# A change to a kernel

A Trainium2 kernel in raw Bass. Each change is traced through the code before it is run; then its result is given, and at the end why.

## The inputs

From the reference program:

~~~python
kernel_name = 'mk_recurrent_d1_jaxref_r4_d7a39b'
~~~

The reference program's inputs, by name, type and shape:

~~~text
L0_attn_hidden_states: float32 [4, 1024, 512]
L0_attn_w_qkvz: float32 [6144, 512]
L0_attn_w_ba: float32 [32, 512]
L0_attn_conv_w: float32 [4096, 4]
L0_attn_dt_bias: float32 [16]
L0_attn_A_log: float32 [16]
L0_attn_norm_weight: float32 [128]
L0_attn_w_out: float32 [512, 2048]
L0_ffn_w_router: float32 [512]
L0_ffn_b_router: float32 []
L0_ffn_norm1_w: float32 [512]
L0_ffn_wv: float32 [512, 512]
L0_ffn_bv: float32 [512]
L0_ffn_wo: float32 [512, 512]
L0_ffn_norm2_w: float32 [512]
L0_ffn_w_gate: float32 [512, 1408]
L0_ffn_w_up: float32 [512, 1408]
L0_ffn_w_down: float32 [1408, 512]
~~~

## The kernel

This version passes the check below. Parts that the changes do not touch are left out, as marked.

~~~python
from contextlib import ExitStack
import numpy as np
import concourse.bass as bass
from concourse import mybir
ALU = mybir.AluOpType
ACT = mybir.ActivationFunctionType
F32 = mybir.dt.float32
F16 = mybir.dt.float16
P = 128
BATCH, T, D = 4, 1024, 512
KT = D // P
FF = 1408
FT = FF // P
NUM_K, NUM_V, TAPS = 8, 16, 4
REP = NUM_V // NUM_K
GROUPS = 2
GK, GV = NUM_K // GROUPS, NUM_V // GROUPS
ROWS_K = 2 * P + 2 * REP * P
GROWS = GK * ROWS_K
HALO = TAPS - 1
PADT = T + HALO
TILE = 256
# ... lines 23 to 28 stand in the diff
BODY_TILES = 2
BODY_CHUNKS = BODY_TILES * CPT
UNITS = BODY_CHUNKS * NB
LEVELS = 7
HALVES = 2
HALF = HEADS // HALVES
PIPE = 3
SCALED = 64.0
HANDOVER, SLACK = 0.1, 0.2
LN_EPS = 1e-5
RMS_EPS = 1e-6
L2_EPS = 1e-6
SCALE = float(P) ** -0.5
C_ID, C_GT, C_ONE, C_LE = range(4)
N_CONST = 4
M_LT, M_LE, M_ID, M_NEG, M_L0T, M_L = 0, 2, 4, 5, 6, 7
N_MASK = M_L + LEVELS
def constants():
    r = np.arange(P)
    c, m = np.zeros((P, N_CONST, P), np.float32), np.zeros((P, N_MASK, P), np.float16)
    c[:, C_ID] = m[:, M_ID] = np.eye(P)
    m[:, M_NEG] = -SCALED * np.eye(P)
    c[:, C_GT] = r[:, None] > r[None, :]
    c[:, C_LE] = r[:, None] <= r[None, :]
    c[:, C_ONE] = 1.0
    for i in range(KPB):
        m[:, M_LT + i] = SCALED * (r[:, None] < r[None, :])
        m[:, M_LE + i] = r[:, None] <= r[None, :]
    for lv in range(LEVELS):
        s = 1 << lv
        a, b = r[:, None] // s, r[None, :] // s
        off = (a // 2 == b // 2) & (a % 2 == 1) & (b % 2 == 0)
        m[:, M_L + lv] = (np.eye(P) - off) / SCALED
    m[:, M_L0T] = m[:, M_L].T
# ... lines 63 to 73 stand in the diff
        wg_sb, wu_sb = sb("wg_sb", [P, KT, FF]), sb("wu_sb", [P, KT, FF])
        wd_sb = sb("wd_sb", [P, FT, D])
# ... lines 76 to 98 stand in the diff
        first, last = s[names[0]].num, s[names[-1]].num
        with nc.Block() as block:
            @block.sync
            def _(sp):
                kp = lambda a: a.rearrange("(k p) n -> p k n", p=P)
                loads = [(ident[:], cst[:, C_ID, :]), (ones[:], cst[:, C_ONE, :]), (wv_sb[:], kp(wv)), (wo_sb[:], kp(wo)), (wg_sb[:], kp(w_gate)), (wu_sb[:], kp(w_up)),
                         (wd_sb[:], kp(w_down)), (wr_sb[:], w_router.partition_broadcast(P)), (br_sb[:], b_router.partition_broadcast(P)),
                         (n1_sb[:], norm1_w), (n2_sb[:], norm2_w), (bv_sb[:], bv)]
                for dst, src in loads:
                    sp.dma_start(dst, src).then_inc(w_in, 16)
                sp.wait_ge(z_set, 1)
                n = 0
                for b in range(BATCH):
                    sp.dma_start(xt_d[:, :, b * PADT:b * PADT + HALO], zero[:, 0:KT * HALO].rearrange("p (k c) -> p k c", k=KT)).then_inc(z_out, 16)
                    n += 1
                for k in range(KT):
# ... lines 115 to 294 stand in the diff
    free, end, order = {}, {}, []
    at, behind = [0] * len(streams), [0.0] * len(streams)
    while len(order) < sum(map(len, streams)):
        could = []
        for i, stream in enumerate(streams):
            if at[i] < len(stream):
                after = needs(stream[at[i]])
                if all(a in end for a in after):
                    engine = length(stream[at[i]])[0][0]
                    could.append((max([free.get(engine, 0.0), behind[i]] + [end[a] for a in after]), i))
        first = min(could)[0]
        when, i = min((c for c in could if c[0] <= first + slack), key=lambda c: c[1])
        step = streams[i][at[i]]
        for engine, time in length(step):
            when = max(when, free.get(engine, 0.0)) + time
            free[engine] = when
# ... lines 311 to 313 left out
        at[i] += 1
        order.append(step)
    return order
def merged(*lists):
    at = [((i + 0.5) / len(steps), n, step) for n, steps in enumerate(lists) for i, step in enumerate(steps)]
    return [step for _, _, step in sorted(at, key=lambda x: x[:2])]
def attention(nc, bank, x, cst, masks, w_qkvz, w_ba, conv_w, dt_bias, a_log, norm_weight, w_out, xt_d, g_d, part_d, out):
    with ExitStack() as ctx:
        def sb(name, shape, dtype=F32):
            return ctx.enter_context(nc.sbuf_tensor(name, shape, dtype))
        def sem(name):
            return ctx.enter_context(nc.semaphore(name))
        con, mask = sb("con", [P, N_CONST, P]), sb("mask", [P, N_MASK, P], F16)
        ident, le, gt, ones = (con[:, i, :] for i in (C_ID, C_LE, C_GT, C_ONE))
        wt = sb("wt", [P, KT, GROWS])
        wba = sb("wba", [P, KT, 4 * GK])
        wot = sb("wot", [P, GV, D])
# ... lines 331 to 333 left out
        mhalf = sb("mhalf2", [P, 16])
# ... lines 335 to 349 left out
        xrow, grow, prow = sb("xrow", [P, D]), sb("grow", [P, D]), sb("prow", [P, D])
        pout, yout = sb("pout", [P, D]), sb("yout", [P, D])
        gm, kqm, gam = sb("gm", [P, HEADS, P]), sb("kqm", [P, 2 * KPB, P]), sb("gam", [P, HEADS, P])
        ltm, pt = sb("ltm", [P, HEADS, P]), sb("pt", [P, PIPE, HEADS, P])
        lth, ltl = sb("lth", [P, 2, HEADS, P], F16), sb("ltl", [P, 2, HEADS, P], F16)
        xyinv, winv = sb("xyinv", [P, HALVES, 2, HALF, P], F16), sb("winv", [P, HALVES, HALF, P], F16)
        errh, errl, cor1, cor2 = (sb(n, [P, HEADS, P], F16) for n in ("errh", "errl", "cor1", "cor2"))
# ... lines 357 to 359 left out
        osq = sb("osq", [P, HEADS, P], F16)
        state = sb("state", [P, GV, P])
        ssq, rms = sb("ssq2", [P, HEADS]), sb("rms", [P, HEADS])
        b_p, b_o, b_tr, b_a, b_i0, b_i1, b_s0, b_s1 = bank
        c_in, c_set = sem("c_in"), sem("c_set")
        names = [
            "wrow0_in", "wrow1_in", "wtr_ps", "wtr_sb", "small_in", "nega",
            "x_in", "pj_ps", "pj_sb", "cv1", "cv2", "cv3", "cv", "silu", "sq_sb", "ss_ps", "ss_sb", "rn_sb",
            "tr_ps", "ktok_sb", "kt_sb", "v_sb", "gt_sb", "gt_exp",
# ... lines 369 to 380 left out
        with nc.Block() as block:
# ... lines 382 to 388 left out
            def _(dve):
                dve.memset(mhalf[:], -0.5).then_inc(c_set, 1)
                dve.wait_ge(c_set, 1)
        def load_weights(g):
            stage = [xnt[:].rearrange("p h c -> p (h c)"), ktok[:].rearrange("p a b h c -> p (a b h c)")[:, 0:GV * P]]
            loads = [("in", r) for r in range(GROWS // P)] + [("out", r) for r in range(D // P)] + [("ba", 0)]
            steps = [(n, kind, r, part) for n, (kind, r) in enumerate(loads) for part in range(GV // 4 if kind == "out" else 1)]
            last_of = {n: i for i, (n, _, _, _) in enumerate(steps)}
            with nc.Block() as block:
                @block.sync
                def _(sp):
                    for n, (kind, r) in enumerate(loads):
                        if n >= 2:
                            sp.wait_ge(s["wtr_ps"], last_of[n - 2] + 1)
                        if kind == "in":
                            sp.dma_start(stage[n % 2][:, 0:D], w_qkvz[bass.ds(g * GROWS + r * P, P), :]).then_inc(s[f"wrow{n % 2}_in"], 16)
                        elif kind == "out":
                            sp.dma_start(stage[n % 2], w_out[r * P:(r + 1) * P, bass.ds(g * (GV * P), GV * P)]).then_inc(s[f"wrow{n % 2}_in"], 16)
                        else:
                            sp.dma_start(stage[n % 2][0:4 * GK, 0:D], w_ba[bass.ds(g * (4 * GK), 4 * GK), :]).then_inc(s[f"wrow{n % 2}_in"], 16)
                    spans = [(0, GK, NUM_K * P, GK * P), (GK, 2 * GK, 0, GK * P), (2 * GK, 4 * GK, 2 * NUM_K * P, GV * P)]
                    for lo, hi, base, width in spans:
                        sp.dma_start(taps[:, lo:hi, :], conv_w[bass.ds(g * width + base, width), :].rearrange("(h p) t -> p h t", p=P)).then_inc(s["small_in"], 16)
                    sp.dma_start(dtb[:], dt_bias[bass.ds(g * GV, GV)].partition_broadcast(P)).then_inc(s["small_in"], 16)
                    sp.dma_start(neg_a[:], a_log[bass.ds(g * GV, GV)].partition_broadcast(P)).then_inc(s["small_in"], 16)
                    sp.wait_ge(s["small_in"], 80)
                @block.tensor
                def _(pe):
                    for i, (n, kind, r, part) in enumerate(steps):
# ... lines 418 to 420 left out
                        rows = 4 * GK if kind == "ba" else P
                        for k in range(4):
                            c = (part * 4 + k) * P
                            t = pe.transpose(bank[i % 2][:, k * P:k * P + rows], stage[n % 2][0:rows, c:c + P], ident[0:rows, 0:rows])
                        t.then_inc(s["wtr_ps"], 1)
                @block.vector
                def _(dve):
                    for i, (n, kind, r, part) in enumerate(steps):
                        dve.wait_ge(s["wtr_ps"], i + 1)
                        src = bank[i % 2][:].rearrange("p (k c) -> p k c", k=4)
# ... lines 431 to 458 left out
        def pe_product(pe, q, i, k):
            kind, h = prods[i]
            n = q * NP + i
            if k == 0:
                if i == 0:
                    pe.wait_ge(s["x_in"], 16 * (q + 1))
# ... lines 465 to 470 left out
            elif kind == "z":
                cc, m = divmod(h, NB)
                w = wt[:, k, :].rearrange("p (h c) -> p h c", h=GK)[:, m * KPB:(m + 1) * KPB, 2 * P + REP * P:ROWS_K]
                j = pe.matmul(b_p[:], xtile[:, k, HALO + cc * P:HALO + (cc + 1) * P], w, **st)
            else:
                j = pe.matmul(b_p[:, 0:4 * GK], xtile[:, k, HALO + h * P:HALO + (h + 1) * P], wba[:, k, :], **st)
            if k == KT - 1:
                j.then_inc(s["pj_ps"], 1)
        def act_product(act, q, par, i):
# ... lines 480 to 482 left out
            if kind in "kqv":
# ... lines 484 to 486 left out
                act.activation(raw[:, f % 2, :], b_p[:, 0:WIN], ACT.Copy).then_inc(s["pj_sb"], 1)
            elif kind == "z":
# ... lines 489 to 491 left out
                act.activation(zs[:, par, cc, m * HEADS:(m + 1) * HEADS, :], b_p[:].rearrange("p (h c) -> p h c", h=HEADS), ACT.Silu).then_inc(s["pj_sb"], 1)
            else:
                act.activation(ba[:, h].rearrange("p k s r -> p (k s r)"), b_p[:, 0:4 * GK], ACT.Copy).then_inc(s["pj_sb"], 1)
        def dve_conv(dve, q, par, i, tap):
# ... lines 496 to 499 left out
            if tap:
                dve.wait_ge(s[done[tap - 1]], n + 1)
                dve.scalar_tensor_tensor(out=acc, in0=src, scalar=taps[:, i, tap:tap + 1], in1=acc, op0=ALU.mult, op1=ALU.add).then_inc(s[done[tap]], 1)
                return
            if q and h == 0:
                if kind == "k":
                    dve.wait_ge(s["sq_sb"], 2 * q - 1)
# ... lines 507 to 514 left out
        def act_silu(act, q, par, j):
            a, upto = ((kraw[:], GK), (qt[:, par], 2 * GK), (vraw[:, 0:HEADS], 2 * GK + HEADS), (vraw[:, HEADS:GV], NF))[j]
            act.wait_ge(s["cv"], q * NF + upto)
            act.activation(a, a, ACT.Silu).then_inc(s["silu"], 1)
        def pool_squares(pool, q, par, j):
            pool.wait_ge(s["silu"], q * N_SILU + j + 1)
            if q or j:
                pool.wait_ge(s["ss_ps"], 2 * q + j)
            a = qt[:, par] if j else kraw[:]
            pool.tensor_tensor(sq[:], a, a, ALU.mult).then_inc(s["sq_sb"], 1)
        def pe_squares(pe, q, j):
            pe.wait_ge(s["sq_sb"], 2 * q + j + 1)
            if j:
                pe.wait_ge(s["ss_sb"], 2 * q + j)
            elif q:
                pe.wait_ge(s["v_sb"], q * UPT)
            for cc in range(CPT):
                for h in range(GK):
                    m = pe.matmul(b_tr[:, cc * GK + h:cc * GK + h + 1], sq[:, h, cc * P:(cc + 1) * P], ones[:, 0:1], start=True, stop=True)
            m.then_inc(s["ss_ps"], 1)
        def dve_squares(dve, q, par, j):
            dve.wait_ge(s["ss_ps"], 2 * q + j + 1)
            dve.tensor_scalar(rn[:, par, :, j * GK:(j + 1) * GK], b_tr[:, 0:CPT * GK].rearrange("p (c h) -> p c h", c=CPT), L2_EPS, None, ALU.add).then_inc(s["ss_sb"], 1)
        def pool_norms(pool, q, par, j):
            pool.wait_ge(s["ss_sb"], 2 * q + j + 1)
            r = rn[:, par, :, j * GK:(j + 1) * GK]
            pool.tensor_tensor(r, r, mhalf[:, 0:CPT * GK].rearrange("p (c h) -> p c h", c=CPT), ALU.pow).then_inc(s["rn_sb"], 1)
# ... lines 542 to 545 left out
        def pe_keys(pe, q, par, cc):
# ... lines 547 to 550 left out
            for h in range(GK):
                t = pe.transpose(b_tr[:, h * P:(h + 1) * P], kraw[:, h, cc * P:(cc + 1) * P], ident)
            t.then_inc(s["tr_ps"], 1)
            pe.wait_ge(s["ktok_sb"], q * CPT + cc + 1)
            for h in range(GK):
                t = pe.transpose(b_tr[:, h * P:(h + 1) * P], ktok[:, par, cc, h, :], ident)
            t.then_inc(s["tr_ps"], 1)
        def dve_keys(dve, q, par, cc):
# ... lines 559 to 562 left out
            dve.tensor_tensor(ktok[:, par, cc], b_tr[:].rearrange("p (h c) -> p h c", h=GK),
                              rn[:, par, cc, 0:GK].unsqueeze(2).broadcast_to([P, GK, P]), ALU.mult).then_inc(s["ktok_sb"], 1)
        def act_keys(act, q, par, cc):
# ... lines 566 to 568 left out
            act.activation(kt[:, par, :, cc * P:(cc + 1) * P], b_tr[:].rearrange("p (h c) -> p h c", h=GK), ACT.Copy).then_inc(s["kt_sb"], 1)
        def pe_values(pe, q, m, cc):
# ... lines 571 to 573 left out
            else:
                pe.wait_ge(s["v_sb"], q * UPT + m * CPT + cc)
            for h in range(HEADS):
                t = pe.transpose(b_tr[:, h * P:(h + 1) * P], vraw[:, m * HEADS + h, cc * P:(cc + 1) * P], ident)
            t.then_inc(s["tr_ps"], 1)
        def act_values(act, q, par, m, cc):
# ... lines 580 to 582 left out
            act.activation(vtok[:, par, cc, m * HEADS:(m + 1) * HEADS, :], b_tr[:].rearrange("p (h c) -> p h c", h=HEADS), ACT.Copy).then_inc(s["v_sb"], 1)
# ... lines 584 to 587 left out
        def dve_gates(dve, q, par, part):
# ... lines 589 to 594 left out
            per_head = lambda a: a.unsqueeze(1).broadcast_to([P, CPT, GV])
            if part == 0:
                dve.wait_ge(s["pj_sb"], q * NP + BA_DONE)
                link(dve.tensor_scalar(by_key(bneg[:]), ba[:, :, :, 0, :], -1.0, 85.0, ALU.mult, ALU.min))
                for r in range(CPT):
                    ins = dve.tensor_tensor(ypos[:, r, :].rearrange("p (k r) -> p k r", r=REP), ba[:, r, :, 1, :], dtb[:].rearrange("p (k r) -> p k r", r=REP), ALU.add)
# ... lines 601 to 608 left out
            link(dve.tensor_scalar(bneg[:], bneg[:], 1.0, None, ALU.add))
            link(dve.reciprocal(bt, bneg[:]))
            link(dve.tensor_scalar(ratio[:], yneg[:], 2.0, None, ALU.add))
# ... lines 612 to 615 left out
            for i in range(SERIES - 2, 0, -1):
                link(dve.scalar_tensor_tensor(out=gd, in0=gd, scalar=1.0 / (2 * i + 1), in1=ratio2[:], op0=ALU.add, op1=ALU.mult))
# ... lines 618 to 674 left out
        def load_tile(sp, q, column):
            if q:
                sp.wait_ge(s["pj_ps"], q * NP)
            sp.dma_start(xtile[:], xt_d[:, :, bass.ds(column, WIN)]).then_inc(s["x_in"], 16)
# ... lines 679 to 694 left out
        def act_gate(act, c):
            act.wait_ge(s["gc_ps"], c + 1)
            if c >= 2:
                act.wait_ge(s["s_sb"], NB * (c - 1))
                act.wait_ge(s["gs_sb"], 3 * (c - 1))
            act.activation(gex[:, c % 2].rearrange("p a h -> p (a h)"), b_a[:, 0:3 * GV], ACT.Exp).then_inc(s["gc_sb"], 1)
        def dve_gate(dve, c):
# ... lines 702 to 711 left out
            dve.tensor_tensor(gamq[:, p].rearrange("p (k r) -> p k r", r=REP), gex[:, p, 0].rearrange("p (k r) -> p k r", r=REP),
                              rn[:, par, cc, GK:2 * GK].unsqueeze(2).broadcast_to([P, GK, REP]), ALU.mult).then_inc(s["gs_sb"], 1)
            dve.tensor_tensor(bend[:, p], gex[:, p, 1], beta[:, par, cc], ALU.mult).then_inc(s["gs_sb"], 1)
        def pool_decay(pool, n):
# ... lines 716 to 720 left out
            pool.tensor_tensor(gm[:], le.unsqueeze(1).broadcast_to([P, HEADS, P]),
                               gdec[:, par, cc, unit_heads(m)].unsqueeze(2).broadcast_to([P, HEADS, P]), ALU.mult).then_inc(s["gm_sb"], 1)
# ... lines 723 to 769 left out
        def pool_matrices(pool, n):
            pool.wait_ge(s["lt_sb"], n + 1)
            pool.tensor_tensor(ltm[:], ltm[:], mask[:, M_NEG, :].unsqueeze(1).broadcast_to([P, HEADS, P]), ALU.subtract).then_inc(s["lti_sb"], 1)
# ... lines 773 to 776 left out
            pool.tensor_tensor(ltl[:, n % 2], ltm[:], lth[:, n % 2], ALU.subtract).then_inc(s["ltl_sb"], 1)
        def act_matrices(act, n):
# ... lines 779 to 784 left out
            act.activation(lth[:, n % 2], ltm[:], ACT.Copy).then_inc(s["lth_sb"], 1)
# ... lines 786 to 836 left out
        def act_merge(act, n, j, lv):
            act.wait_ge(s[f"xy_ps{j}"], at_merge(n, lv))
            act.activation(xyinv[:, j].rearrange("p a h c -> p (a h c)"), b_inv[j][:], ACT.Copy).then_inc(s[f"xy_sb{j}"], 1)
# ... lines 840 to 845 left out
        def act_error(act, n, j):
# ... lines 847 to 850 left out
            act.activation(errh[:, half_heads(j)], pair(left(j)), ACT.Copy).then_inc(s[f"eh_sb{j}"], 1)
        def dve_error(dve, n, j):
# ... lines 853 to 855 left out
            dve.tensor_tensor(errl[:, half_heads(j)], pair(left(j)), errh[:, half_heads(j)], ALU.subtract).then_inc(s[f"el_sb{j}"], 1)
# ... lines 857 to 860 left out
        def act_first(act, n, j):
# ... lines 862 to 865 left out
            act.activation(cor1[:, half_heads(j)], pair(right(j)), ACT.Copy, scale=-1.0 / SCALED).then_inc(s[f"c1_sb{j}"], 1)
# ... lines 867 to 869 left out
        def dve_second(dve, n, j):
# ... lines 871 to 873 left out
            dve.scalar_tensor_tensor(out=cor2[:, half_heads(j)], in0=pair(left(j)), scalar=-1.0 / SCALED, in1=cor1[:, half_heads(j)],
                                     op0=ALU.mult, op1=ALU.add).then_inc(s[f"c2_sb{j}"], 1)
# ... lines 876 to 881 left out
        def act_third(act, n, j):
# ... lines 883 to 885 left out
            act.activation(yfin[:, n % 2, half_heads(j)], pair(right(j)), ACT.Copy, scale=-1.0 / SCALED).then_inc(s[f"yf_sb{j}"], 1)
# ... lines 887 to 894 left out
        def dve_recall(dve, n):
# ... lines 896 to 900 left out
            if par:
                dve.wait_ge(s["v_sb"], par * UPT)
# ... lines 903 to 933 left out
        def act_eps(act, n):
            act.wait_ge(s["e_ps"], n + 1)
            act.activation(reps[:], quad(b_s0), ACT.Copy).then_inc(s["e_sb"], 1)
# ... lines 937 to 981 left out
        def pool_rms(pool, n):
            pool.wait_ge(s["sn_sb"], n + 1)
            if n:
                pool.wait_ge(s["xn_sb"], n)
            pool.tensor_scalar(rms[:], ssq[:], 1.0 / P, RMS_EPS, ALU.mult, ALU.add).then_inc(s["rm1_sb"], 1)
            pool.wait_ge(s["rm1_sb"], n + 1)
            pool.tensor_tensor(rms[:], rms[:], mhalf[:, 0:HEADS], ALU.pow).then_inc(s["rm_sb"], 1)
            pool.wait_ge(s["rm_sb"], n + 1)
            pool.tensor_tensor(tq[:, n % 2], tq[:, n % 2], rms[:].unsqueeze(2).broadcast_to([P, HEADS, P]), ALU.mult).then_inc(s["xn_sb"], 1)
# ... lines 991 to 999 left out
        def act_turn(act, n):
# ... lines 1001 to 1004 left out
            act.activation(xnt[:, unit_heads(m)], quad(b_o), ACT.Identity, scale=nw[:, 0:1]).then_inc(s["xt_sb"], 1)
# ... lines 1006 to 1011 left out
        def dve_out(dve, c):
# ... lines 1013 to 1017 left out
            dve.tensor_tensor(pout[:], b_o[:], prow[:], ALU.add).then_inc(s["po_sb"], 1)
        def pool_out(pool, c):
# ... lines 1020 to 1024 left out
            pool.tensor_tensor(yout[:], yout[:], xrow[:], ALU.add).then_inc(s["yo_sb"], 1)
        def store(sp, c, row):
            sp.dma_start(part_d[bass.ds(row + c * P, P), :], pout[:]).then_inc(s["stored"], 16)
            sp.dma_start(out[bass.ds(row + c * P, P), :], yout[:]).then_inc(s["stored"], 16)
# ... lines 1029 to 1112 left out
            "core": [step for n in units for step in core_steps(n)], "out": [step for n in units for step in out_steps(n)],
# ... lines 1114 to 1118 left out
        with nc.Fori(0, GROUPS) as g:
# ... lines 1120 to 1141 left out
            with nc.Fori(0, BATCH) as b:
# ... lines 1143 to 1148 left out
                with nc.Fori(0, T // (BODY_TILES * TILE)) as half:
                    row = b * T + half * (BODY_TILES * TILE)
                    with nc.Block() as block:
                        @block.sync
                        def _(sp):
                            load_tile(sp, 0, b * PADT + half * (BODY_TILES * TILE) + TILE)
                            for c in range(BODY_CHUNKS):
                                if c:
                                    sp.wait_ge(s["yo_sb"], c)
                                for dst, src in ((prow, part_d), (grow, g_d), (xrow, x)):
                                    sp.dma_start(dst[:], src[bass.ds(row + c * P, P), :]).then_inc(s["rows_in"], 16)
# ... lines 1160 to 1275 left out
def program(nc, x, cst, masks, w_qkvz, w_ba, conv_w, dt_bias, a_log, norm_weight, w_out,
            w_router, b_router, norm1_w, wv, bv, wo, norm2_w, w_gate, w_up, w_down, out):
    xt_d = nc.dram_tensor("xt_scratch", (P, KT, BATCH * PADT + WIN), F32, kind="Internal").ap()
    g_d = nc.dram_tensor("g_scratch", (BATCH * T, D), F32, kind="Internal").ap()
    part_d = nc.dram_tensor("part_scratch", (BATCH * T, D), F32, kind="Internal").ap()
    with ExitStack() as ctx:
        bank = [ctx.enter_context(nc.psum_tensor(f"bank{i}", [P, 512], F32)) for i in range(8)]
# ... lines 1283 to 1294 left out
        args.append(nc.dram_tensor(name, a.shape, mybir.dt.from_np(a.dtype), kind="ExternalInput").ap())
# ... lines 1296 to 1304 left out
        elif name in ("norm1_w", "norm2_w", "bv"):
# ... lines 1306 to 1311 left out
~~~

## The check

Each version is built for the chip and then run in the instruction-level simulator with its race detector on. The run must end, and the outputs must be finite and agree with the reference within bounds. A version can fail by a data race, a semaphore race, a deadlock, NaN or inf, wrong values, a read of memory that it has not written, or a refusal by the build. The simulator fills memory that was never written with NaN and refuses most reads of bytes that still belong to an earlier tile.

## Change 1, to the kernel above

~~~diff
--- before.py
+++ after.py
@@ -23,6 +23,7 @@
 CPT = TILE // P
 WIN = TILE + HALO
 FTILE = 512
+RUN_TILES = 4
 HEADS = 4
 KPB = HEADS // REP
 NB = GV // HEADS
@@ -63,11 +64,12 @@
     return c, m
 def feed_forward(nc, bank, x, cst, w_router, b_router, norm1_w, wv, bv, wo, norm2_w, w_gate, w_up, w_down, xt_d, g_d, part_d):
     with ExitStack() as ctx:
-        def sb(name, shape):
-            return ctx.enter_context(nc.sbuf_tensor(name, shape, F32))
+        def sb(name, shape, dtype=F32):
+            return ctx.enter_context(nc.sbuf_tensor(name, shape, dtype))
         def sem(name):
             return ctx.enter_context(nc.semaphore(name))
         NJ = FTILE // P
+        BUFS = 3
         ident = sb("f_ident", [P, P])
         ones = sb("f_ones", [P, P])
         wv_sb, wo_sb = sb("wv_sb", [P, KT, D]), sb("wo_sb", [P, KT, D])
@@ -76,23 +78,23 @@
         wr_sb, br_sb = sb("wr_sb", [P, D]), sb("br_sb", [P, 1])
         n1_sb, n2_sb, bv_sb = sb("n1_sb", [P, KT]), sb("n2_sb", [P, KT]), sb("bv_sb", [P, KT])
         eps_sb, mhalf = sb("eps_sb", [P, 1]), sb("mhalf", [P, NJ])
-        zero = sb("zero", [P, FTILE])
-        xn = sb("xn", [P, NJ, D])
-        junk, junk2 = sb("junk", [P, D]), sb("junk2", [P, D])
+        xn = sb("xn", [P, BUFS, NJ, D])
+        junk, junk2 = sb("junk", [P, D], F16), sb("junk2", [P, D], F16)
         stats, mv = sb("stats", [P, NJ, 6]), sb("mv", [P, NJ, 2])
         rstd, ssq, r1 = sb("rstd", [P, NJ]), sb("ssq", [P, NJ]), sb("r1", [P, NJ])
-        score, routed, kept = sb("score", [P, NJ]), sb("routed", [P, NJ]), sb("kept", [P, NJ])
-        h1 = sb("h1", [P, NJ, D])
+        score, routed, kept = sb("score", [P, NJ]), sb("routed", [P, 2, NJ]), sb("kept", [P, 2, NJ])
+        h1 = sb("h1", [P, 2, D])
         xt, h1t = sb("xt", [P, KT, FTILE]), sb("h1t", [P, KT, FTILE])
-        vt, ht = sb("vt", [P, KT, FTILE]), sb("ht", [P, KT, FTILE])
-        hsq = sb("hsq", [P, KT, FTILE])
+        vt = sb("vt", [P, KT, FTILE])
+        hsq = vt
+        ht, h2t = sb("ht", [P, 2, KT, FTILE]), sb("h2t", [P, 2, KT, FTILE])
         r2, r2diag = sb("r2", [P, NJ]), sb("r2diag", [P, NJ, P])
-        h2t = h1t
         gate = sb("gate", [P, 2, FTILE])
+        zero = gate[:, 0]
         hid = sb("hid", [P, FT, FTILE])
-        sel, g_sb = sb("sel", [P, 2, D]), sb("g_sb", [P, 2, D])
+        sel = sb("sel", [P, 2, D])
         w_in, z_set, z_out = sem("w_in"), sem("z_set"), sem("z_out")
-        names = ["x_in", "stat", "mvs", "var", "rst", "xnd", "sqd", "r1a", "r1d", "msk", "h1d", "tr", "xtd", "h1td",
+        names = ["x_in", "stat", "mvs", "var", "rst", "xnd", "sqd", "scr", "r1a", "r1d", "rtd", "kpt", "h1d", "trx", "trh", "xtd", "h1td",
                  "xt_out", "v_ps", "v_sb", "a_ps", "h_sb", "sq_sb", "ss_ps", "ms_sb", "r2_sb", "r2diag", "r2_ps", "h2_sb", "g_ps", "u_ps", "g_act",
                  "hid_sb", "d_ps", "xk", "selw", "g_done", "g_out0", "g_out1"]
         s = {n: sem("f_" + n) for n in names}
@@ -115,180 +117,305 @@
                     sp.dma_start(xt_d[:, k, BATCH * PADT:BATCH * PADT + WIN], zero[:, 0:WIN]).then_inc(z_out, 16)
                     n += 1
                 for r in range(BATCH * T // P):
-                    sp.dma_start(part_d[r * P:(r + 1) * P, :], zero[:]).then_inc(z_out, 16)
+                    sp.dma_start(part_d[r * P:(r + 1) * P, :], zero).then_inc(z_out, 16)
                     n += 1
                 sp.wait_ge(z_out, 16 * n)
                 sp.wait_ge(w_in, 16 * len(loads))
             @block.gpsimd
             def _(pool):
-                pool.memset(zero[:], 0.0).then_inc(z_set, 1)
+                pool.memset(zero, 0.0).then_inc(z_set, 1)
                 pool.memset(eps_sb[:], RMS_EPS)
                 pool.memset(mhalf[:], -0.5)
-        with nc.Fori(0, BATCH) as b, nc.Fori(0, T // FTILE) as half:
-            row = b * T + half * FTILE
+        def pool_layernorm(pool, u):
+            pool.wait_ge(s["mvs"], NJ * (u + 1))
+            pool.tensor_scalar(rstd[:], mv[:, :, 1], LN_EPS, None, ALU.add).then_inc(s["var"], 1)
+            pool.wait_ge(s["var"], u + 1)
+            pool.tensor_tensor(rstd[:], rstd[:], mhalf[:], ALU.pow).then_inc(s["rst"], 1)
+            pool.wait_ge(s["sqd"], NJ * (u + 1))
+            if u:
+                pool.wait_ge(s["h1d"], NJ * u)
+            pool.tensor_scalar(r1[:], ssq[:], 1.0 / D, RMS_EPS, ALU.mult, ALU.add).then_inc(s["r1a"], 1)
+            pool.wait_ge(s["r1a"], u + 1)
+            pool.tensor_tensor(r1[:], r1[:], mhalf[:], ALU.pow).then_inc(s["r1d"], 1)
+        def pool_rms(pool, u):
+            pool.wait_ge(s["ms_sb"], u + 1)
+            pool.tensor_tensor(r2[:], r2[:], mhalf[:], ALU.pow).then_inc(s["r2_sb"], 1)
+        def dve_stats(dve, u):
+            dve.wait_ge(s["x_in"], 16 * (u + 1))
+            for j in range(NJ):
+                dve.bn_stats(stats[:, j, :], xn[:, u % BUFS, j, :]).then_inc(s["stat"], 1)
+            if u:
+                dve.wait_ge(s["xnd"], NJ * u)
+                dve.wait_ge(s["var"], u)
+            for j in range(NJ):
+                dve.wait_ge(s["stat"], NJ * u + j + 1)
+                dve.bn_aggr(mv[:, j, :], stats[:, j, :]).then_inc(s["mvs"], 1)
+        def dve_normalise(dve, u):
+            dve.wait_ge(s["rst"], u + 1)
+            for j in range(NJ):
+                rows = xn[:, u % BUFS, j, :]
+                dve.tensor_scalar(rows, rows, mv[:, j, 0:1], rstd[:, j:j + 1], ALU.subtract, ALU.mult).then_inc(s["xnd"], 1)
+        def dve_router(dve, u):
+            for j in range(NJ):
+                n, rows = NJ * u + j, xn[:, u % BUFS, j, :]
+                dve.wait_ge(s["xnd"], n + 1)
+                if n:
+                    dve.wait_ge(s["sqd"], n)
+                    dve.wait_ge(s["scr"], n)
+                if u and j == 0:
+                    dve.wait_ge(s["r1a"], u)
+                dve.tensor_tensor_reduce(junk[:], rows, rows, 1.0, 0.0, ALU.mult, ALU.add, ssq[:, j:j + 1]).then_inc(s["sqd"], 1)
+                dve.tensor_tensor_reduce(junk2[:], rows, wr_sb[:], 1.0, 0.0, ALU.mult, ALU.add, score[:, j:j + 1]).then_inc(s["scr"], 1)
+            dve.wait_ge(s["scr"], NJ * (u + 1))
+            dve.tensor_scalar(routed[:, u % 2], score[:], br_sb[:, 0:1], 0.0, ALU.add, ALU.is_gt).then_inc(s["rtd"], 1)
+            dve.wait_ge(s["rtd"], u + 1)
+            dve.tensor_scalar(kept[:, u % 2], routed[:, u % 2], -1.0, 1.0, ALU.mult, ALU.add).then_inc(s["kpt"], 1)
+        def pe_columns(pe, u):
+            for j in range(NJ):
+                n = NJ * u + j
+                pe.wait_ge(s["xnd"], n + 1)
+                if n:
+                    pe.wait_ge(s["xtd"], n)
+                if u and j == 0:
+                    pe.wait_ge(s["h_sb"], KT * u)
+                for k in range(KT):
+                    i = pe.transpose(bank[0][:, k * P:(k + 1) * P], xn[:, u % BUFS, j, k * P:(k + 1) * P], ident[:])
+                i.then_inc(s["trx"], 1)
+                pe.wait_ge(s["h1d"], n + 1)
+                if n:
+                    pe.wait_ge(s["h1td"], n)
+                for k in range(KT):
+                    i = pe.transpose(bank[1][:, k * P:(k + 1) * P], h1[:, j % 2, k * P:(k + 1) * P], ident[:])
+                i.then_inc(s["trh"], 1)
+        def act_columns(act, u):
+            if u:
+                act.wait_ge(s["h_sb"], KT * u)
+                act.wait_ge(s["xt_out"], 16 * u)
+            for j in range(NJ):
+                act.wait_ge(s["trx"], NJ * u + j + 1)
+                act.activation(xt[:, :, j * P:(j + 1) * P], bank[0][:].rearrange("p (k c) -> p k c", k=KT), ACT.Copy).then_inc(s["xtd"], 1)
+        def dve_columns(dve, u):
+            dve.wait_ge(s["r1d"], u + 1)
+            for j in range(NJ + 1):
+                if j < NJ:
+                    n = NJ * u + j
+                    if n >= 2:
+                        dve.wait_ge(s["trh"], n - 1)
+                    dve.tensor_scalar(h1[:, j % 2], xn[:, u % BUFS, j, :], r1[:, j:j + 1], None, ALU.mult).then_inc(s["h1d"], 1)
+                if j:
+                    dve.wait_ge(s["trh"], NJ * u + j)
+                    if u and j == 1:
+                        dve.wait_ge(s["v_ps"], KT * u)
+                    dve.tensor_tensor(h1t[:, :, (j - 1) * P:j * P], bank[1][:].rearrange("p (k c) -> p k c", k=KT),
+                                      n1_sb[:].unsqueeze(2).broadcast_to([P, KT, P]), ALU.mult).then_inc(s["h1td"], 1)
+        def pe_attn(pe, u):
+            pe.wait_ge(s["h1td"], NJ * (u + 1))
+            for e in range(KT):
+                if e >= 2:
+                    pe.wait_ge(s["v_sb"], KT * u + e - 1)
+                elif u > 1:
+                    pe.wait_ge(s["g_act"], FT * (u - 1))
+                for k in range(KT):
+                    i = pe.matmul(bank[2 + e % 2][:], wv_sb[:, k, e * P:(e + 1) * P], h1t[:, k, :], start=(k == 0), stop=(k == KT - 1))
+                i.then_inc(s["v_ps"], 1)
+            pe.wait_ge(s["v_sb"], KT * (u + 1))
+            pe.wait_ge(s["xtd"], NJ * (u + 1))
+            for c in range(KT):
+                if c >= 2:
+                    pe.wait_ge(s["h_sb"], KT * u + c - 1)
+                for k in range(KT):
+                    i = pe.matmul(bank[c % 2][:], wo_sb[:, k, c * P:(c + 1) * P], vt[:, k, :], start=(k == 0), stop=(k == KT - 1))
+                i.then_inc(s["a_ps"], 1)
+        def act_attn(act, u):
+            if u:
+                act.wait_ge(s["ss_ps"], u)
+            for e in range(KT):
+                act.wait_ge(s["v_ps"], KT * u + e + 1)
+                act.activation(vt[:, e, :], bank[2 + e % 2][:], ACT.Identity, bias=bv_sb[:, e:e + 1]).then_inc(s["v_sb"], 1)
+            act.wait_ge(s["a_ps"], KT * (u + 1))
+            for k in range(KT):
+                act.wait_ge(s["h_sb"], KT * u + k + 1)
+                act.activation(hsq[:, k, :], ht[:, u % 2, k, :], ACT.Square).then_inc(s["sq_sb"], 1)
+        def dve_attn(dve, u):
+            dve.wait_ge(s["xtd"], NJ * (u + 1))
+            if u > 1:
+                dve.wait_ge(s["d_ps"], NJ * (u - 1))
+            for k in range(KT):
+                dve.wait_ge(s["a_ps"], KT * u + k + 1)
+                dve.tensor_tensor(ht[:, u % 2, k, :], bank[k % 2][:], xt[:, k, :], ALU.add).then_inc(s["h_sb"], 1)
+        def pe_sums(pe, u):
+            pe.wait_ge(s["sq_sb"], KT * (u + 1))
+            if u > 1:
+                pe.wait_ge(s["selw"], NJ * (u - 1))
+            for j in range(NJ):
+                for k in range(KT):
+                    i = pe.matmul(bank[7][:, j:j + 1], hsq[:, k, j * P:(j + 1) * P], ones[:, 0:1], start=(k == 0), stop=(k == KT - 1))
+            i.then_inc(s["ss_ps"], 1)
+        def act_sums(act, u):
+            act.wait_ge(s["ss_ps"], u + 1)
+            if u:
+                act.wait_ge(s["r2diag"], NJ * u)
+            act.activation(r2[:], bank[7][:, 0:NJ], ACT.Identity, scale=1.0 / D, bias=eps_sb[:, 0:1]).then_inc(s["ms_sb"], 1)
+        def dve_diagonal(dve, u):
+            dve.wait_ge(s["r2_sb"], u + 1)
+            if u:
+                dve.wait_ge(s["r2_ps"], u)
+            for j in range(NJ):
+                dve.tensor_scalar(r2diag[:, j], ident[:], r2[:, j:j + 1], None, ALU.mult).then_inc(s["r2diag"], 1)
+        def pe_factors(pe, u):
+            pe.wait_ge(s["ms_sb"], u + 1)
+            for j in range(NJ):
+                pe.wait_ge(s["r2diag"], NJ * u + j + 1)
+                i = pe.matmul(bank[7][:, j * P:(j + 1) * P], ones[:], r2diag[:, j], start=True, stop=True)
+            i.then_inc(s["r2_ps"], 1)
+        def dve_norm2(dve, u):
+            dve.wait_ge(s["r2_ps"], u + 1)
+            if u > 1:
+                dve.wait_ge(s["u_ps"], FT * (u - 1))
+            for k in range(KT):
+                dve.scalar_tensor_tensor(out=h2t[:, u % 2, k, :], in0=ht[:, u % 2, k, :], scalar=n2_sb[:, k:k + 1], in1=bank[7][:],
+                                         op0=ALU.mult, op1=ALU.mult).then_inc(s["h2_sb"], 1)
+        def pe_gate_up(pe, u, f):
+            n = FT * u + f
+            if f == 0:
+                pe.wait_ge(s["h2_sb"], KT * (u + 1))
+                pe.wait_ge(s["v_sb"], KT * min(u + 2, RUN_TILES))
+            if n >= 2:
+                pe.wait_ge(s["g_act"], n - 1)
+            for k in range(KT):
+                i = pe.matmul(bank[2 + f % 2][:], wg_sb[:, k, f * P:(f + 1) * P], h2t[:, u % 2, k, :], start=(k == 0), stop=(k == KT - 1))
+            i.then_inc(s["g_ps"], 1)
+            if n >= 2:
+                pe.wait_ge(s["hid_sb"], n - 1 if f >= 2 else FT * u)
+            for k in range(KT):
+                i = pe.matmul(bank[4 + f % 2][:], wu_sb[:, k, f * P:(f + 1) * P], h2t[:, u % 2, k, :], start=(k == 0), stop=(k == KT - 1))
+            i.then_inc(s["u_ps"], 1)
+        def act_gate(act, u, f):
+            n = FT * u + f
+            act.wait_ge(s["g_ps"], n + 1)
+            if f >= 2:
+                act.wait_ge(s["hid_sb"], n - 1)
+            elif u:
+                act.wait_ge(s["hid_sb"], FT * u)
+            act.activation(gate[:, f % 2, :], bank[2 + f % 2][:], ACT.Silu).then_inc(s["g_act"], 1)
+        def dve_hidden(dve, u, f):
+            n = FT * u + f
+            dve.wait_ge(s["u_ps"], n + 1)
+            dve.wait_ge(s["g_act"], n + 1)
+            if u and f == 0:
+                dve.wait_ge(s["d_ps"], NJ * u)
+            dve.tensor_tensor(hid[:, f, :], bank[4 + f % 2][:], gate[:, f % 2, :], ALU.mult).then_inc(s["hid_sb"], 1)
+        def pe_down(pe, u, j):
+            n, out = NJ * u + j, bank[6 + j % 2]
+            if n >= 2:
+                pe.wait_ge(s["selw"], n - 1)
+            if j == 1:
+                pe.wait_ge(s["h2_sb"], KT * min(u + 2, RUN_TILES))
+            for k in range(KT):
+                pe.matmul(out[:, k * P:(k + 1) * P], ht[:, u % 2, k, j * P:(j + 1) * P], ident[:], start=(k == 0), stop=False, skip_group_check=True)
+            pe.wait_ge(s["hid_sb"], FT * (u + 1))
+            for f in range(FT):
+                i = pe.matmul(out[:], hid[:, f, j * P:(j + 1) * P], wd_sb[:, f, :], start=False, stop=(f == FT - 1), skip_group_check=True)
+            i.then_inc(s["d_ps"], 1)
+        def dve_select(dve, u, j):
+            n = NJ * u + j
+            if n >= 2:
+                dve.wait_ge(s[f"g_out{j % 2}"], 16 * (n // 2))
+            dve.wait_ge(s["kpt"], u + 1)
+            dve.tensor_scalar(sel[:, j % 2, :], xn[:, u % BUFS, j, :], kept[:, u % 2, j:j + 1], None, ALU.mult).then_inc(s["xk"], 1)
+            dve.wait_ge(s["xk"], n + 1)
+            dve.wait_ge(s["d_ps"], n + 1)
+            dve.scalar_tensor_tensor(out=sel[:, j % 2, :], in0=bank[6 + j % 2][:], scalar=routed[:, u % 2, j:j + 1], in1=sel[:, j % 2, :],
+                                     op0=ALU.mult, op1=ALU.add).then_inc(s["selw"], 1)
+        def act_select(act, u, j):
+            act.wait_ge(s["selw"], NJ * u + j + 1)
+            act.activation(sel[:, j % 2, :], sel[:, j % 2, :], ACT.Silu).then_inc(s["g_done"], 1)
+        with nc.Fori(0, BATCH * T // (RUN_TILES * FTILE)) as run:
+            row = run * (RUN_TILES * FTILE)
+            column = run * (RUN_TILES * FTILE // T * PADT)
             with nc.Block() as block:
                 @block.sync
                 def _(sp):
-                    sp.dma_start(xn[:], x[bass.ds(row, FTILE), :].rearrange("(j p) d -> p j d", p=P)).then_inc(s["x_in"], 16)
-                    sp.wait_ge(s["xtd"], NJ)
-                    sp.dma_start(xt_d[:, :, bass.ds(b * PADT + HALO + half * FTILE, FTILE)], xt[:]).then_inc(s["xt_out"], 16)
-                    for j in range(NJ):
-                        sp.wait_ge(s["g_done"], j + 1)
-                        sp.dma_start(g_d[bass.ds(row + j * P, P), :], g_sb[:, j % 2, :]).then_inc(s[f"g_out{j % 2}"], 16)
-                    sp.wait_ge(s["xt_out"], 16)
+                    def load(u):
+                        sp.dma_start(xn[:, u % BUFS], x[bass.ds(row + u * FTILE, FTILE), :].rearrange("(j p) d -> p j d", p=P)).then_inc(s["x_in"], 16)
+                    load(0)
+                    for u in range(RUN_TILES + 1):
+                        if u + 1 < RUN_TILES:
+                            if u >= 2:
+                                sp.wait_ge(s["xk"], NJ * (u - 1))
+                                sp.wait_ge(s["h1d"], NJ * (u - 1))
+                            sp.wait_ge(s["x_in"], 16 * (u + 1))
+                            load(u + 1)
+                        if u < RUN_TILES:
+                            sp.wait_ge(s["xtd"], NJ * (u + 1))
+                            at = u * FTILE // T * PADT + HALO + u * FTILE % T
+                            sp.dma_start(xt_d[:, :, bass.ds(column + at, FTILE)], xt[:]).then_inc(s["xt_out"], 16)
+                        if u:
+                            for j in range(NJ):
+                                sp.wait_ge(s["g_done"], NJ * (u - 1) + j + 1)
+                                sp.dma_start(g_d[bass.ds(row + (u - 1) * FTILE + j * P, P), :], sel[:, j % 2, :]).then_inc(s[f"g_out{j % 2}"], 16)
+                    sp.wait_ge(s["xt_out"], 16 * RUN_TILES)
                     for p in range(2):
-                        sp.wait_ge(s[f"g_out{p}"], 8 * NJ)
+                        sp.wait_ge(s[f"g_out{p}"], 8 * NJ * RUN_TILES)
                 @block.gpsimd
                 def _(pool):
-                    pool.wait_ge(s["mvs"], NJ)
-                    pool.tensor_scalar(rstd[:], mv[:, :, 1], LN_EPS, None, ALU.add).then_inc(s["var"], 1)
-                    pool.wait_ge(s["var"], 1)
-                    pool.tensor_tensor(rstd[:], rstd[:], mhalf[:, 0:NJ], ALU.pow).then_inc(s["rst"], 1)
-                    pool.wait_ge(s["sqd"], NJ)
-                    pool.tensor_scalar(r1[:], ssq[:], 1.0 / D, RMS_EPS, ALU.mult, ALU.add).then_inc(s["r1a"], 1)
-                    pool.wait_ge(s["r1a"], 1)
-                    pool.tensor_tensor(r1[:], r1[:], mhalf[:, 0:NJ], ALU.pow).then_inc(s["r1d"], 1)
-                    pool.wait_ge(s["ms_sb"], 1)
-                    pool.tensor_tensor(r2[:], r2[:], mhalf[:], ALU.pow).then_inc(s["r2_sb"], 1)
+                    pool_layernorm(pool, 0)
+                    for u in range(RUN_TILES):
+                        pool_rms(pool, u)
+                        if u + 1 < RUN_TILES:
+                            pool_layernorm(pool, u + 1)
                 @block.vector
                 def _(dve):
-                    dve.wait_ge(s["x_in"], 16)
-                    for j in range(NJ):
-                        dve.bn_stats(stats[:, j, :], xn[:, j, :]).then_inc(s["stat"], 1)
-                    for j in range(NJ):
-                        dve.wait_ge(s["stat"], j + 1)
-                        dve.bn_aggr(mv[:, j, :], stats[:, j, :]).then_inc(s["mvs"], 1)
-                    dve.wait_ge(s["rst"], 1)
-                    for j in range(NJ):
-                        dve.tensor_scalar(xn[:, j, :], xn[:, j, :], mv[:, j, 0:1], rstd[:, j:j + 1], ALU.subtract, ALU.mult).then_inc(s["xnd"], 1)
-                    for j in range(NJ):
-                        dve.wait_ge(s["xnd"], j + 1)
-                        if j:
-                            dve.wait_ge(s["sqd"], j)
-                        dve.tensor_tensor_reduce(junk[:], xn[:, j, :], xn[:, j, :], 1.0, 0.0, ALU.mult, ALU.add, ssq[:, j:j + 1]).then_inc(s["sqd"], 1)
-                        if j:
-                            dve.wait_ge(s["msk"], j)
-                        dve.tensor_tensor_reduce(junk2[:], xn[:, j, :], wr_sb[:], 1.0, 0.0, ALU.mult, ALU.add, score[:, j:j + 1]).then_inc(s["msk"], 1)
-                    dve.wait_ge(s["msk"], NJ)
-                    dve.tensor_scalar(routed[:], score[:], br_sb[:, 0:1], 0.0, ALU.add, ALU.is_gt).then_inc(s["msk"], 1)
-                    dve.wait_ge(s["msk"], NJ + 1)
-                    dve.tensor_scalar(kept[:], routed[:], -1.0, 1.0, ALU.mult, ALU.add).then_inc(s["msk"], 1)
-                    dve.wait_ge(s["r1d"], 1)
-                    for j in range(NJ):
-                        dve.tensor_scalar(h1[:, j, :], xn[:, j, :], r1[:, j:j + 1], None, ALU.mult).then_inc(s["h1d"], 1)
-                    for j in range(NJ):
-                        dve.wait_ge(s["tr"], 2 * j + 2)
-                        dve.tensor_tensor(h1t[:, :, j * P:(j + 1) * P], bank[1][:].rearrange("p (k c) -> p k c", k=KT),
-                                          n1_sb[:].unsqueeze(2).broadcast_to([P, KT, P]), ALU.mult).then_inc(s["h1td"], 1)
-                    dve.wait_ge(s["xtd"], NJ)
-                    for k in range(KT):
-                        dve.wait_ge(s["a_ps"], k + 1)
-                        dve.tensor_tensor(ht[:, k, :], bank[k % 2][:], xt[:, k, :], ALU.add).then_inc(s["h_sb"], 1)
-                    dve.wait_ge(s["r2_sb"], 1)
-                    for j in range(NJ):
-                        dve.tensor_scalar(r2diag[:, j], ident[:], r2[:, j:j + 1], None, ALU.mult).then_inc(s["r2diag"], 1)
-                    dve.wait_ge(s["r2_ps"], 1)
-                    for k in range(KT):
-                        dve.scalar_tensor_tensor(out=h2t[:, k, :], in0=ht[:, k, :], scalar=n2_sb[:, k:k + 1], in1=bank[2][:],
-                                                 op0=ALU.mult, op1=ALU.mult).then_inc(s["h2_sb"], 1)
-                    for f in range(FT):
-                        dve.wait_ge(s["u_ps"], f + 1)
-                        dve.wait_ge(s["g_act"], f + 1)
-                        dve.tensor_tensor(hid[:, f, :], bank[4 + f % 2][:], gate[:, f % 2, :], ALU.mult).then_inc(s["hid_sb"], 1)
-                    dve.wait_ge(s["msk"], NJ + 2)
-                    for j in range(NJ):
-                        if j >= 2:
-                            dve.wait_ge(s["g_done"], j - 1)
-                        dve.tensor_scalar(sel[:, j % 2, :], xn[:, j, :], kept[:, j:j + 1], None, ALU.mult).then_inc(s["xk"], 1)
-                        dve.wait_ge(s["xk"], j + 1)
-                        dve.wait_ge(s["d_ps"], j + 1)
-                        dve.scalar_tensor_tensor(out=sel[:, j % 2, :], in0=bank[6 + j % 2][:], scalar=routed[:, j:j + 1], in1=sel[:, j % 2, :],
-                                                 op0=ALU.mult, op1=ALU.add).then_inc(s["selw"], 1)
+                    dve_stats(dve, 0)
+                    dve_normalise(dve, 0)
+                    dve_router(dve, 0)
+                    for u in range(RUN_TILES + 1):
+                        if u < RUN_TILES:
+                            dve_columns(dve, u)
+                            dve_attn(dve, u)
+                        for f in range(FT):
+                            if u:
+                                dve_hidden(dve, u - 1, f)
+                            if u < RUN_TILES and f == 0:
+                                dve_diagonal(dve, u)
+                            if u < RUN_TILES and f == 2:
+                                dve_norm2(dve, u)
+                            if u + 1 < RUN_TILES and f == 4:
+                                dve_stats(dve, u + 1)
+                            if u + 1 < RUN_TILES and f == 6:
+                                dve_normalise(dve, u + 1)
+                            if u + 1 < RUN_TILES and f == 8:
+                                dve_router(dve, u + 1)
+                        if u:
+                            for j in range(NJ):
+                                dve_select(dve, u - 1, j)
                 @block.scalar
                 def _(act):
-                    for j in range(NJ):
-                        act.wait_ge(s["tr"], 2 * j + 1)
-                        act.activation(xt[:, :, j * P:(j + 1) * P], bank[0][:].rearrange("p (k c) -> p k c", k=KT), ACT.Copy).then_inc(s["xtd"], 1)
-                    for e in range(KT):
-                        act.wait_ge(s["v_ps"], e + 1)
-                        act.activation(vt[:, e, :], bank[2 + e % 2][:], ACT.Identity, bias=bv_sb[:, e:e + 1]).then_inc(s["v_sb"], 1)
-                    for k in range(KT):
-                        act.wait_ge(s["h_sb"], k + 1)
-                        act.activation(hsq[:, k, :], ht[:, k, :], ACT.Square).then_inc(s["sq_sb"], 1)
-                    act.wait_ge(s["ss_ps"], 1)
-                    act.activation(r2[:], bank[2][:, 0:NJ], ACT.Identity, scale=1.0 / D, bias=eps_sb[:, 0:1]).then_inc(s["ms_sb"], 1)
-                    for f in range(FT):
-                        act.wait_ge(s["g_ps"], f + 1)
-                        if f >= 2:
-                            act.wait_ge(s["hid_sb"], f - 1)
-                        act.activation(gate[:, f % 2, :], bank[2 + f % 2][:], ACT.Silu).then_inc(s["g_act"], 1)
-                    for j in range(NJ):
-                        act.wait_ge(s["selw"], j + 1)
-                        if j >= 2:
-                            act.wait_ge(s[f"g_out{j % 2}"], 16 * (j // 2))
-                        act.activation(g_sb[:, j % 2, :], sel[:, j % 2, :], ACT.Silu).then_inc(s["g_done"], 1)
+                    for u in range(RUN_TILES + 1):
+                        if u < RUN_TILES:
+                            act_columns(act, u)
+                            act_attn(act, u)
+                            act_sums(act, u)
+                        if u:
+                            for f in range(FT):
+                                act_gate(act, u - 1, f)
+                            for j in range(NJ):
+                                act_select(act, u - 1, j)
                 @block.tensor
                 def _(pe):
-                    for j in range(NJ):
-                        pe.wait_ge(s["xnd"], j + 1)
-                        if j:
-                            pe.wait_ge(s["xtd"], j)
-                        for k in range(KT):
-                            i = pe.transpose(bank[0][:, k * P:(k + 1) * P], xn[:, j, k * P:(k + 1) * P], ident[:])
-                        i.then_inc(s["tr"], 1)
-                        pe.wait_ge(s["h1d"], j + 1)
-                        if j:
-                            pe.wait_ge(s["h1td"], j)
-                        for k in range(KT):
-                            i = pe.transpose(bank[1][:, k * P:(k + 1) * P], h1[:, j, k * P:(k + 1) * P], ident[:])
-                        i.then_inc(s["tr"], 1)
-                    pe.wait_ge(s["h1td"], NJ)
-                    for e in range(KT):
-                        if e >= 2:
-                            pe.wait_ge(s["v_sb"], e - 1)
-                        for k in range(KT):
-                            i = pe.matmul(bank[2 + e % 2][:], wv_sb[:, k, e * P:(e + 1) * P], h1t[:, k, :], start=(k == 0), stop=(k == KT - 1))
-                        i.then_inc(s["v_ps"], 1)
-                    pe.wait_ge(s["v_sb"], KT)
-                    pe.wait_ge(s["xtd"], NJ)
-                    for c in range(KT):
-                        if c >= 2:
-                            pe.wait_ge(s["h_sb"], c - 1)
-                        for k in range(KT):
-                            i = pe.matmul(bank[c % 2][:], wo_sb[:, k, c * P:(c + 1) * P], vt[:, k, :], start=(k == 0), stop=(k == KT - 1))
-                        i.then_inc(s["a_ps"], 1)
-                    pe.wait_ge(s["sq_sb"], KT)
-                    for j in range(NJ):
-                        for k in range(KT):
-                            i = pe.matmul(bank[2][:, j:j + 1], hsq[:, k, j * P:(j + 1) * P], ones[:, 0:1], start=(k == 0), stop=(k == KT - 1))
-                    i.then_inc(s["ss_ps"], 1)
-                    pe.wait_ge(s["ms_sb"], 1)
-                    for j in range(NJ):
-                        pe.wait_ge(s["r2diag"], j + 1)
-                        i = pe.matmul(bank[2][:, j * P:(j + 1) * P], ones[:], r2diag[:, j], start=True, stop=True)
-                    i.then_inc(s["r2_ps"], 1)
-                    pe.wait_ge(s["h2_sb"], KT)
-                    for f in range(FT):
-                        if f >= 2:
-                            pe.wait_ge(s["g_act"], f - 1)
-                        for k in range(KT):
-                            i = pe.matmul(bank[2 + f % 2][:], wg_sb[:, k, f * P:(f + 1) * P], h2t[:, k, :], start=(k == 0), stop=(k == KT - 1))
-                        i.then_inc(s["g_ps"], 1)
-                        if f >= 2:
-                            pe.wait_ge(s["hid_sb"], f - 1)
-                        for k in range(KT):
-                            i = pe.matmul(bank[4 + f % 2][:], wu_sb[:, k, f * P:(f + 1) * P], h2t[:, k, :], start=(k == 0), stop=(k == KT - 1))
-                        i.then_inc(s["u_ps"], 1)
-                    for j in range(NJ):
-                        if j >= 2:
-                            pe.wait_ge(s["selw"], j - 1)
-                        out = bank[6 + j % 2]
-                        for k in range(KT):
-                            pe.matmul(out[:, k * P:(k + 1) * P], ht[:, k, j * P:(j + 1) * P], ident[:], start=(k == 0), stop=False, skip_group_check=True)
+                    for u in range(RUN_TILES + 1):
+                        if u < RUN_TILES:
+                            pe_columns(pe, u)
+                            pe_attn(pe, u)
+                            pe_sums(pe, u)
                         for f in range(FT):
-                            pe.wait_ge(s["hid_sb"], f + 1)
-                            i = pe.matmul(out[:], hid[:, f, j * P:(j + 1) * P], wd_sb[:, f, :], start=False, stop=(f == FT - 1), skip_group_check=True)
-                        i.then_inc(s["d_ps"], 1)
+                            if u:
+                                pe_gate_up(pe, u - 1, f)
+                            if u < RUN_TILES and f == 2:
+                                pe_factors(pe, u)
+                        if u:
+                            for j in range(NJ):
+                                pe_down(pe, u - 1, j)
             nc.gpsimd.sem_clear(range(first, last + 1))
             nc.all_engine_barrier()
 def scheduled(streams, length, needs, loose, slack=SLACK):
~~~

### Trace

1. Hunks in order.
 - `RUN_TILES = 4` is new, and `sb` takes a dtype.
 - `xn` gets 3 slots. `junk` and `junk2` become F16. `routed`, `kept`, `h1`, `ht` and `h2t` get 2 slots each.
 - `hsq` aliases `vt`, `zero` aliases `gate[:, 0]`, and `g_sb` goes.
 - Semaphore `tr` splits into `trx`/`trh`, and `msk` into `scr`/`rtd`/`kpt`.
 - Scratch zeroing reads `zero` without `[:]`.
 - The per-tile block becomes helpers over u = 0..3. Tile u-1's MLP is interleaved with tile u's attention and tile u+1's normalisation. Sums and factors move to bank 7.
 - One Fori runs BATCH*T/2048 = 2 trips.

2. Space, in bytes per partition.
 - Weights: 16384 + 45056 + 22528 = 83968. `ident`/`ones` 1024, `wr_sb` 2048 and small ones 72 give 87112.
 - `xn` 24576, junks 2048, and stats with the small tiles about 272 give 114008.
 - `h1` 4096, `xt`/`h1t` 16384, `vt` 8192, `ht`/`h2t` 32768 give 175448.
 - `r2` and `r2diag` 2064, `gate` 4096, `hid` 22528, `sel` 4096 give 208232.
 - The Trainium skill's SBUF page leaves about 208 KiB (212992) usable. About 4.7 KB remain, so it fits.

3. Addresses. `column` = run*(2048//1024*1027) = run*2054. For u=2, `at` = 1027+3+0, the start of the second batch row. For u=3 it is 1027+3+512. Both match the old `b * PADT + HALO + half * FTILE`. The `zero` slice is 512 F32, written by the gpsimd memset and waited through `z_set`. `gate` is reused only after the setup block.

4. Banks 0/1. `pe_columns(1)` waits `h_sb` 4, so the bank 0/1 attention results are consumed. Later j wait `xtd` n and `h1td` n. The `wo` matmuls follow waits on `h1td` NJ*(u+1) and `xtd` NJ*(u+1). No overlap remains.

5. Banks 2..5. Does `pe_gate_up(1, 0)`, n=11, overwrite bank 2 while gate n=10 reads it? Its own `g_act` wait asks only for 10. `pe_attn(2)` came earlier and waited `g_act` 11. For the last tile, n=33, `pe_down(2, j)` waited `hid_sb` 33, and hidden n=32 waited `g_act` 33. Attention's use of bank 2 is closed by `v_sb` KT*min(u+2, 4). Bank 4/5 reuse at f<2 waits `hid_sb` FT*u.

6. Bank 7. `pe_sums(1)` follows `sq_sb` 8, which follows `h_sb` 8, from DVE instructions queued after `dve_norm2(0)`; the Trainium skill calls the DVE queue strict FIFO. `pe_factors(1)` waits `ms_sb` 2. `pe_down(0, 1)` waits `h2_sb` 8, after `dve_norm2(1)` has read the bank. `pe_sums(2)` waits `selw` 4. Each user is separated.

7. Cycle of waits? At u=1 the PE runs columns(1), attn(1), sums(1), then gate_up(0,0..2), then factors(1).
 - DVE runs hidden(0,0), then diagonal(1), which needs `r2_sb` 2. That comes from ACT sums(1) and Pool, both ahead of the gates.
 - PE factors(1) needs `r2diag` 8, available after hidden(0,0). DVE norm2(1) follows hidden(0,2), whose `u_ps` 3 precedes factors(1).
 - SP issues load(2) at its u=1, before the `g_done` waits. Load(3) follows `xk` 4, reached at the end of iteration 1, and stats(3) is needed only in iteration 2.
 The schedule moves forward.

8. `xn` slots. Load(3) goes into slot 0 behind `xk` 4 and `h1d` 4. SP has passed `xtd` 4, so PE's transposes of tile 0 are finished too. Tile 2 is fresh in slot 2. Three slots match the real lifetime: tile u-1 awaits select while tile u is in attention and tile u+1 is normalised.

9. `ht`, `h2t`, `sel`. `dve_attn(2)` waits `d_ps` 4 before rewriting `ht[0]`; `dve_norm2(2)` waits `u_ps` 11 before `h2t[0]`. `sel` slot n%2 waits `g_out` 16*(n//2): n=4 needs 32 on `g_out0`, the stores of n=0 and n=2. ACT's in-place Silu precedes the store through `g_done`.

10. `routed` and `kept` have the same three-tile lifetime as `xn`, but only two slots. Can a slot be rewritten before its reader?
 - DVE in iteration u runs hidden(u-1, f), with `if u + 1 < RUN_TILES and f == 8: dve_router(dve, u + 1)`, and only after the f loop `dve_select(dve, u - 1, j)`.
 - u=0: router(1) writes slot 1. Router(0), before the loop, wrote slot 0.
 - u=1: at f=8 router(2) executes `dve.tensor_scalar(routed[:, u % 2], ...)` with u=2, so slot 0, and `kept` slot 0 likewise. Then select(0, 0..3) reads `kept[:, 0, j]` and `routed[:, 0, j]`.
 - Tile 0's decisions have had no reader yet and are gone. Its output is mixed with tile 2's decisions.

11. Does any line save tile 0's values or hold router(2) back? Router(2) waits only on `xnd`, `sqd`, `scr`, `r1a` and `rtd`, none raised by select(0). `dve.wait_ge(s["kpt"], u + 1)` asks for `kpt` 1, met long before, while the queue order already puts the `kpt` 3 write ahead. No wait could repair this, since overwrite precedes read in program order. The order is fixed on every schedule.

12. Other trips. u=2: router(3) writes slot 1, then select(1) reads slot 1, wrong too. u=3: no router(4), so select(2) finds its own values, and select(3) also does. Hence tiles 0 and 1 of each run of four are misrouted in `g_d`: half of all rows use another tile's 0/1 flags.

13. Size of the error. A row whose flag differs gets Silu of the LayerNorm row in place of Silu of the MLP result, or the reverse. Both are finite and far apart. `g_d` is loaded as `grow` for the final output; the lines that combine it are left out.

14. Is there also an unordered access? Select(0,0) reads `kept` slot 0 behind `kpt` 1, but the last write there raised `kpt` 3. Between them stand only hidden(0,9) and hidden(0,10), whose `u_ps`/`g_act` waits trace back to at most `hid_sb` 9, before the router. The Trainium skill says a DVE read right after a DVE write is unsafe without a semaphore, yet that one intervening DVE op removes it, and here there are two. A strict detector could still report this pair as a data race. The `routed` read is covered by `d_ps`, which follows `hid_sb` 11.

15. Weighing. Banks, loads, stores and the wait order close. The certain fault is the two-slot `routed`/`kept`, overwritten by router(u+1) before select(u-1). It should show as finite wrong outputs. The second risk is the detector reporting the `kept` pair first.

Verdict before the run: it gives wrong values (chance of passing: 4 in 100).

### Result

The version failed with a data race.

~~~text
RaceCondition: Single-core race (core 0)
READ(kept) without proper synchronization with prior op WRITE(kept) which is DVE instruction #139, but this READ is only synchronized with DVE instructions through #138.
Prior Instruction I-586 : DVE TensorScalarPtr wait:S[f_rtd]>=3 out=[dt.float32@kept_set:[[8, 128], [1, 4]]] in=[dt.float32@routed_set:[[8, 128], [1, 4]], -1, 1] op0=AluOpType.mult reverse0=False op1=AluOpType.add reverse1=False apply_transpose=False is_tensor_scalar_addr=False is_scalar_tensor_tensor=False is_tensor_tensor_scan=False negate_second_output=False  update:S[f_kpt]++1
Current Instruction I-594 : DVE TensorScalarPtr wait:S[f_kpt]>=1 out=[dt.float32@sel_set:[[1024, 128], [1, 512]]] in=[dt.float32@xn_set:[[6144, 128], [1, 512]], dt.float32@kept_set:[[8, 128], [1, 1]]] op0=AluOpType.mult reverse0=False op1=AluOpType.bypass reverse1=False apply_transpose=False is_tensor_scalar_addr=False is_scalar_tensor_tensor=False is_tensor_tensor_scan=False negate_second_output=False  update:S[f_xk]++1
~~~

## Trying a fix

Steps 10 and 14 found this. I-586, DVE #139, is router(2)'s `kept` write raising `kpt` 3; I-594 is select(0, 0), which asks for `kpt` 1 and reaches only #138. Both tiles share slot 0, so `routed` and `kept` need `BUFS` slots; a stronger wait would keep wrong flags.

~~~diff
--- before.py
+++ after.py
@@ -83,5 +83,5 @@
         stats, mv = sb("stats", [P, NJ, 6]), sb("mv", [P, NJ, 2])
         rstd, ssq, r1 = sb("rstd", [P, NJ]), sb("ssq", [P, NJ]), sb("r1", [P, NJ])
-        score, routed, kept = sb("score", [P, NJ]), sb("routed", [P, 2, NJ]), sb("kept", [P, 2, NJ])
+        score, routed, kept = sb("score", [P, NJ]), sb("routed", [P, BUFS, NJ]), sb("kept", [P, BUFS, NJ])
         h1 = sb("h1", [P, 2, D])
         xt, h1t = sb("xt", [P, KT, FTILE]), sb("h1t", [P, KT, FTILE])
@@ -168,7 +168,7 @@
                 dve.tensor_tensor_reduce(junk2[:], rows, wr_sb[:], 1.0, 0.0, ALU.mult, ALU.add, score[:, j:j + 1]).then_inc(s["scr"], 1)
             dve.wait_ge(s["scr"], NJ * (u + 1))
-            dve.tensor_scalar(routed[:, u % 2], score[:], br_sb[:, 0:1], 0.0, ALU.add, ALU.is_gt).then_inc(s["rtd"], 1)
+            dve.tensor_scalar(routed[:, u % BUFS], score[:], br_sb[:, 0:1], 0.0, ALU.add, ALU.is_gt).then_inc(s["rtd"], 1)
             dve.wait_ge(s["rtd"], u + 1)
-            dve.tensor_scalar(kept[:, u % 2], routed[:, u % 2], -1.0, 1.0, ALU.mult, ALU.add).then_inc(s["kpt"], 1)
+            dve.tensor_scalar(kept[:, u % BUFS], routed[:, u % BUFS], -1.0, 1.0, ALU.mult, ALU.add).then_inc(s["kpt"], 1)
         def pe_columns(pe, u):
             for j in range(NJ):
@@ -323,8 +323,8 @@
                 dve.wait_ge(s[f"g_out{j % 2}"], 16 * (n // 2))
             dve.wait_ge(s["kpt"], u + 1)
-            dve.tensor_scalar(sel[:, j % 2, :], xn[:, u % BUFS, j, :], kept[:, u % 2, j:j + 1], None, ALU.mult).then_inc(s["xk"], 1)
+            dve.tensor_scalar(sel[:, j % 2, :], xn[:, u % BUFS, j, :], kept[:, u % BUFS, j:j + 1], None, ALU.mult).then_inc(s["xk"], 1)
             dve.wait_ge(s["xk"], n + 1)
             dve.wait_ge(s["d_ps"], n + 1)
-            dve.scalar_tensor_tensor(out=sel[:, j % 2, :], in0=bank[6 + j % 2][:], scalar=routed[:, u % 2, j:j + 1], in1=sel[:, j % 2, :],
+            dve.scalar_tensor_tensor(out=sel[:, j % 2, :], in0=bank[6 + j % 2][:], scalar=routed[:, u % BUFS, j:j + 1], in1=sel[:, j % 2, :],
                                      op0=ALU.mult, op1=ALU.add).then_inc(s["selw"], 1)
         def act_select(act, u, j):
~~~

Router(2) now writes slot 2, so select(0) reads what `kpt` 1 announced. Router(3) reuses slot 0 only after select(0): `xk` 4 covers its `kept` reads, and `selw` 4, through `pe_sums(2)` and diagonal(2), its `routed` reads. The cost is 32 bytes per partition against about 4.7 KB free. The risk is a second fault after the point where the first run stopped; the printed waits show none. Chance of passing: 90 in 100.

The patched version passed the check.

The run confirms that three slots for `routed` and `kept` remove the race, and that the outputs then agree with the reference; the patched version was not run on a chip. The patch cures the fault, adds no wait and gives up no overlap, at 32 bytes per partition. The allocation and the indexing were tested together, so neither is proven alone. No other printed buffer shows the same slip.

## Why change 1 failed

The message supplies the deciding rule: a read must be ordered by waits, its own or earlier ones, or by an explicit drain, after the last write of those bytes, even on one engine. Before the change, one tile's flags were written and read within a trip, behind the wait on `msk` for `NJ + 2`, its last write.

A chip is harmed: program order destroys flags that `dve_select` has not read. This follows from the printed order; the failing run stopped before outputs were compared. A stale read is unlikely there, since an intervening DVE op removed it in the measurement that step 14 names.

The trace in hindsight. Step 15 went wrong, not the search: it put finite wrong outputs first and the race report second. Step 14 let the intervening-op observation weigh against the detector. The printed code argued otherwise: `dve.wait_ge(s["scr"], n)` before `junk2` is reused, and `dve.wait_ge(s["rtd"], u + 1)`, are waits between DVE ops. An unordered pair stops the run at the access, before any output is compared.

A later `kpt` count would have closed the reported pair alone; wrong values would then be the expected failure.

Step 2's "about 272" recounts to 256, so its total is 208216; the conclusion stands.

To carry over. When a software pipeline carries a buffer across iterations, even a small one of flags, count its slots from first write to last read. If a slot is overwritten early, also check whether the reader's wait, or any chain of waits before it, covers the last write, since the race report comes before any comparison of values.
